# A change to a kernel

A Trainium2 kernel in Tile for eight cores. Each change is traced through the code before it is run; then its result is given, and at the end why.

## The inputs

From the reference program:

~~~python
kernel_name = 'mk_adj_resnorm_d2_adj_r2_a782b7'
_drawn_inputs = setup_float32
def setup_float32(seed: int=0):
    np.random.seed(seed)
    _w = jnp.asarray
    def _rec_inputs():
        import jax
        import jax.numpy as jnp
        _gk = jax.random.key(0)
        x = -0.0002928 + 1 * jax.random.normal(jax.random.fold_in(_gk, 1), (2048, 512), jnp.float32)
        _a = jax.random.bernoulli(jax.random.fold_in(_gk, 2), 0.00390625, (2048, 2048))
        _af = _a.astype(jnp.float32)
        adj = _af
        return (x, adj)
    x, adj = _rec_inputs()
    def _L0_gnn_setup():
        import jax, jax.numpy as jnp
        import numpy as np
        N = 2048
        D_IN = 512
        H = 16
        DH = D_IN // H
        ALPHA = 0.2
        MASK_VAL = -65500.0
        key = jax.random.key(0)
        ks = jax.random.split(key, 7)
        x = jax.random.normal(ks[0], (N, D_IN), dtype=jnp.float32)
        adj = jax.random.randint(ks[1], (N, N), 0, 2).astype(jnp.float32)
        s = 1.0 / np.sqrt(D_IN)
        W_seq = jax.random.normal(ks[2], (D_IN, D_IN), dtype=jnp.float32) * s
        a1 = jax.random.normal(ks[3], (DH,), dtype=jnp.float32) / np.sqrt(DH)
        a2 = jax.random.normal(ks[4], (DH,), dtype=jnp.float32) / np.sqrt(DH)
        W_out = jax.random.normal(ks[5], (D_IN, D_IN), dtype=jnp.float32) * s
        b_out = jax.random.normal(ks[6], (D_IN,), dtype=jnp.float32) * 0.01
        return {'x': x, 'adj': adj, 'W_seq': W_seq, 'a1': a1, 'a2': a2, 'W_out': W_out, 'b_out': b_out}
    _L0_gnn_all = _L0_gnn_setup()
    _L0_gnn_in = {k: v for k, v in _L0_gnn_all.items() if k in ('W_seq', 'a1', 'a2', 'W_out', 'b_out')}
    del _L0_gnn_all
    def _L1_gnn_setup():
        import jax, jax.numpy as jnp
        import numpy as np
        N = 4096
        D = 512
        def adjacent_mat(adj):
            adj = adj + jnp.eye(adj.shape[0], dtype=adj.dtype)
            deg = jnp.sum(adj, axis=1)
            dinv = jnp.where(deg > 0, deg ** (-0.5), 0.0).astype(adj.dtype)
            return dinv[:, None] * adj * dinv[None, :]
        key = jax.random.key(0)
        k1, k2 = jax.random.split(key)
        x = jax.random.normal(k1, (N, D), dtype=jnp.float32)
        Coefficient2 = 1e-08 * jnp.ones((N, N), dtype=jnp.float32)
        A = jax.random.uniform(k2, (N, N), dtype=jnp.float32)
        return {'x': x, 'Coefficient2': Coefficient2, 'A': A}
    _L1_gnn_all = _L1_gnn_setup()
    _L1_gnn_in = {k: v for k, v in _L1_gnn_all.items() if k in ()}
    del _L1_gnn_all
    return {'x': x, 'adj': adj, 'L0_gnn_W_seq': _L0_gnn_in['W_seq'], 'L0_gnn_a1': _L0_gnn_in['a1'], 'L0_gnn_a2': _L0_gnn_in['a2'], 'L0_gnn_W_out': _L0_gnn_in['W_out'], 'L0_gnn_b_out': _L0_gnn_in['b_out']}
def setup_float32(seed=0):
    import zlib
    import numpy as np
    out = dict(_drawn_inputs(seed))
    spreads = {}
    factors = {}
    for name, (base, spread) in spreads.items():
        noise = np.random.default_rng([zlib.crc32(name.encode()), seed]).standard_normal(out[name].shape)
        drawn = base * np.exp(spread * noise) if base else spread * noise
        out[name] = jnp.asarray(drawn.astype(out[name].dtype))
    for name, factor in factors.items():
        out[name] = (out[name] * factor).astype(out[name].dtype)
    return out
def setup_inputs():
    return {k: jnp.asarray(v).astype(jnp.bfloat16) for k, v in setup_float32(0).items()}
~~~

## The kernel

This version passes the check below.

~~~python
from contextlib import ExitStack
from concourse import mybir
import concourse.bass as bass
from concourse.masks import make_identity
from concourse.replica_groups import get_cc_xor_peer_info
BF = mybir.dt.bfloat16
F32 = mybir.dt.float32
ALU = mybir.AluOpType
ACTF = mybir.ActivationFunctionType
AX = mybir.AxisListType
N, D, H, DH = 2048, 512, 16, 32
R = 256
JT = 16
HE = 9
HA = H - HE
NP = 4
HV = DH + 1
VW = H * HV
HW = HE * HV + 1
FW = VW + 2 * H
GROUPS = [list(range(8))]
LN_EPS = 1e-5
CLAMP = 24.5
S2MAX = 30.0
FAR = 1048576.0
ITILES = ((0, 96), (96, 96), (192, 64))
NC = 4
CW = D // NC
def input_shard_spec():
    return {}
def kernel(tc, ins, outs):
    nc = tc.nc
    x_in, adj = ins["x"], ins["adj"]
    w_in, a1_in, a2_in = ins["L0_gnn_W_seq"], ins["L0_gnn_a1"], ins["L0_gnn_a2"]
    wo_in, b_in = ins["L0_gnn_W_out"], ins["L0_gnn_b_out"]
    out = outs[0]
    with ExitStack() as ctx:
        cst = ctx.enter_context(tc.tile_pool(name="cst", bufs=1))
        wk = ctx.enter_context(tc.tile_pool(name="wk", bufs=2))
        ps = ctx.enter_context(tc.tile_pool(name="ps", bufs=5, space=bass.MemoryType.PSUM))
        ap_ = ctx.enter_context(tc.tile_pool(name="ap_", bufs=1, space=bass.MemoryType.PSUM))
        sh = ctx.enter_context(tc.tile_pool(name="sh", bufs=1))
        big = ctx.enter_context(tc.tile_pool(name="big", bufs=2))
        ctx.enter_context(tc.manual_schedule())
        V, A, G, P = nc.vector, nc.scalar, nc.gpsimd, nc.tensor
        def bank(shape, dt, name):
            return ps.tile(shape, dt, name=name, tag="bank")
        def held(i, shape, dt, name):
            return ap_.tile(shape, dt, name=name, tag=f"att{i}")
        x_sb = cst.tile([128, 2, D], BF, name="x_sb")
        w_sb = cst.tile([128, 4, D], BF, name="w_sb")
        wo_sb = cst.tile([128, 4, D], BF, name="wo_sb")
        ar = cst.tile([128, 3, N], BF, name="ar")
        ac = cst.tile([128, JT, R], BF, name="ac")
        a12 = cst.tile([128, 2, DH], BF, name="a12")
        b_bc = cst.tile([128, D], BF, name="b_bc")
        A.dma_start(a12[:, 0, :], a1_in[:].partition_broadcast(128))
        A.dma_start(a12[:, 1, :], a2_in[:].partition_broadcast(128))
        for i in range(2):
            nc.sync.dma_start(w_sb[:, 2 * i:2 * i + 2], w_in.rearrange("(k p) f -> p k f", p=128)[:, 2 * i:2 * i + 2])
        pid = nc.sync.partition_id()
        nc.sync.dma_start(x_sb[:], x_in[bass.ds(pid * R, R), :].rearrange("(t p) f -> p t f", p=128))
        for q, (lo, n) in enumerate(ITILES):
            nc.sync.dma_start(ar[0:n, q, :], adj[bass.ds(pid * R + lo, n), :])
        zero = cst.tile([128, 512], BF, name="zero")
        V.memset(zero[:], 0.0)
        warm = bank([128, 512], F32, "warm")
        def keep_warm(n):
            for _ in range(n):
                P.matmul(warm[:], zero[:, 0:128], zero[:], start=True, stop=True)
        keep_warm(8)
        tiny = cst.tile([128, 1], F32, name="tiny")
        A.activation(tiny[:], zero[:, 0:1], ACTF.Exp)
        ident = cst.tile([128, 128], BF, name="ident")
        make_identity(nc, ident[:])
        ident2 = cst.tile([128, 128], BF, name="ident2")
        ones = cst.tile([128, 128], BF, name="ones")
        V.memset(ones[:], 1.0)
        mhalf = cst.tile([128, 2], F32, name="mhalf")
        V.memset(mhalf[:], -0.5)
        wa = cst.tile([128, 4, 112], BF, name="wa")
        V.memset(wa[:], 0.0)
        mr = sh.tile([128, 3, N], BF, name="mr", tag="b")
        V.memset(mr[64:96, 2, :], 0.0)
        V.tensor_scalar(out=ident2[:], in0=ident[:], scalar1=2.0, scalar2=None, op0=ALU.mult)
        dg = cst.tile([128, 3, HE, 96], BF, name="dg")
        G.memset(dg[64:96, 2], 0.0)
        G.memset(dg[96:112], -1.0)
        G.affine_select(out=dg[96:112].rearrange("p q h i -> p q h i"), in_=dg[96:112], compare_op=ALU.is_equal, fill=0.0, base=0,
                        pattern=[[0, 3], [-1, HE], [0, 96]], channel_multiplier=1)
        dm = cst.tile([128, DH], BF, name="dm")
        bm = cst.tile([128, 4], BF, name="bm")
        with nc.allow_low_precision("sums of an identity"):
            V.tensor_reduce(out=dm[:], in_=ident[:].rearrange("p (g d) -> p d g", d=DH), axis=AX.X, op=ALU.add)
            V.tensor_reduce(out=bm[:], in_=ident[:].rearrange("p (g d) -> p g d", d=DH), axis=AX.X, op=ALU.add)
        ad = cst.tile([128, 2, DH], BF, name="ad")
        V.tensor_tensor(out=ad[:], in0=a12[:], in1=dm[:].unsqueeze(1).to_broadcast([128, 2, DH]), op=ALU.mult)
        acol = cst.tile([128, 2], F32, name="acol")
        V.tensor_reduce(out=acol[:], in_=ad[:], axis=AX.X, op=ALU.add)
        blk = cst.tile([128, 2, 4], BF, name="blk")
        V.tensor_tensor(out=blk[:], in0=acol[:].unsqueeze(2).to_broadcast([128, 2, 4]), in1=bm[:].unsqueeze(1).to_broadcast([128, 2, 4]), op=ALU.mult)
        wT = cst.tile([128, 4, D], BF, name="wT")
        pw = [bank([128, 2, D], BF, f"pw{i}") for i in range(2)]
        for k in range(4):
            for c in range(4):
                P.transpose(pw[c // 2][:, c % 2, k * 128:(k + 1) * 128], w_sb[:, k, c * 128:(c + 1) * 128], ident[:])
        A.copy(wT[:, 0:2], pw[0][:])
        V.tensor_copy(wT[:, 2:4], pw[1][:])
        xT = cst.tile([128, 4, R], BF, name="xT")
        px = bank([128, 2, 4, 128], BF, "px")
        for t in range(2):
            for k in range(4):
                P.transpose(px[:, t, k, :], x_sb[:, t, k * 128:(k + 1) * 128], ident[:])
        for t in range(2):
            V.tensor_copy(xT[:, :, t * 128:(t + 1) * 128], px[:, t])
        pwa = bank([128, 4, 4, 2, 4], F32, "pwa")
        for k in range(4):
            for c in range(4):
                P.matmul(pwa[:, k, c], wT[:, c, k * 128:(k + 1) * 128], blk[:], start=True, stop=True, skip_group_check=True)
        V.tensor_copy(wa[:, :, 96:112].rearrange("p k (c g) -> p k c g", g=4), pwa[:, :, :, 1, :])
        s1w = cst.tile([128, 4, H], BF, name="s1w")
        A.copy(s1w[:].rearrange("p k (c g) -> p k c g", g=4), pwa[:, :, :, 0, :])
        A.copy(wa[:, :, 0:HA], s1w[:, :, HE:H])
        A.copy(wa[:, :, HA:H], s1w[:, :, 0:HE])
        seq = [held(t, [128, D], F32, f"seq{t}") for t in range(2)]
        sc = held(2, [128, 2, H], F32, "sc")
        def project(t):
            for k in range(4):
                P.matmul(seq[t][:], xT[:, k, t * 128:(t + 1) * 128], w_sb[:, k, :], start=(k == 0), stop=(k == 3))
        project(0)
        for t in range(2):
            for k in range(4):
                P.matmul(sc[:, t, :], xT[:, k, t * 128:(t + 1) * 128], wa[:, k, 96:112], start=(k == 0), stop=(k == 3), skip_group_check=True)
        sT_ps = bank([112, R], F32, "sT_ps")
        for k in range(4):
            P.matmul(sT_ps[:], wa[:, k, :], xT[:, k, :], start=(k == 0), stop=(k == 3))
        pc = bank([128, 3, HE], F32, "pc")
        for q, (lo, n) in enumerate(ITILES):
            for k in range(4):
                P.matmul(pc[0:n, q, :], xT[:, k, lo:lo + n], wa[:, k, HA:H], start=(k == 0), stop=(k == 3), skip_group_check=True)
        project(1)
        rm = cst.tile([128, 3], F32, name="rm")
        V.memset(rm[:], 1.0)
        rd_ = cst.tile([128, 3, 96], BF, name="rd_")
        ec = cst.tile([128, 3, HE], F32, name="ec")
        eb = cst.tile([128, 3, HE], BF, name="eb")
        def row_max(q):
            n = ITILES[q][1]
            V.tensor_scalar(out=mr[0:n, q, :], in0=ar[0:n, q, :], scalar1=-3e38, scalar2=None, op0=ALU.max, op1=ALU.max, accum_out=rm[0:n, q:q + 1])
        def row_mask(q):
            n = ITILES[q][1]
            V.tensor_scalar(out=mr[0:n, q, :], in0=ar[0:n, q, :], scalar1=rm[0:n, q:q + 1], scalar2=None, op0=ALU.is_equal)
        arT = cst.tile([128, JT, R], BF, name="arT")
        mT = cst.tile([128, JT, R], BF, name="mT")
        rmb = cst.tile([128, R], BF, name="rmb")
        ebc = cst.tile([128, HA, R], BF, name="ebc")
        def transpose_group(j4):
            pm = bank([128, 4, R], BF, "pm")
            for q, (lo, n) in enumerate(ITILES):
                for g in range(4):
                    jb = j4 * 4 + g
                    P.transpose(pm[:, g, lo:lo + n], ar[0:n, q, jb * 128:(jb + 1) * 128], ident[0:n, 0:n])
            A.copy(arT[:, j4 * 4:j4 * 4 + 4, :], pm[:])
        def mask_group(j4):
            V.tensor_tensor(out=mT[:, j4 * 4:j4 * 4 + 4, :], in0=arT[:, j4 * 4:j4 * 4 + 4, :], in1=rmb[:].unsqueeze(1).to_broadcast([128, 4, R]), op=ALU.is_equal)
        row_max(0)
        rT = cst.tile([128, R], BF, name="rT")
        s1c = cst.tile([HA, R], F32, name="s1c")
        eT = cst.tile([HA, R], BF, name="eT")
        mine_f = cst.tile([128, 2, FW // 2], F32, name="mine_f")
        every_f = sh.tile([128, 2, 8, FW // 2], F32, name="every_f", tag="a")
        mine = mine_f[:].bitcast(BF)
        every = every_f[:].bitcast(BF)
        mv = mine[:, :, 0:VW].rearrange("p t (h c) -> p t h c", c=HV)
        e1 = cst.tile([128, 2, H], F32, name="e1")
        rb = cst.tile([128, 2, H], BF, name="rb")
        mine2 = cst.tile([128, 2, HW], BF, name="mine2")
        every2 = cst.tile([128, 2, 8, HW], BF, name="every2")
        s2m = cst.tile([128, 2], F32, name="s2m")
        s2q = cst.tile([128, H], F32, name="s2q")
        less = cst.tile([1, 1], BF, name="less")
        V.memset(less[:], -float(N))
        with tc.collective(replica_groups=GROUPS, shared_outs=[mr[96:112, q] for q in range(3)] + [t_[:, t] for t_ in (every_f, every2) for t in range(2)], sems=5) as cc:
            A.activation(e1[:], sc[:], ACTF.Exp)
            A.activation(rT[96:112], sT_ps[96:112], ACTF.Exp, scale=-0.8)
            rinc = 0
            for q in range(3):
                rinc += cc.remote_dma_broadcast_einops(mr[96:112, q].rearrange("p (r i) -> p r i", r=8), rT[96:112], remote_sem=cc.sems[2], repeat="R p f -> S p R f")
            cc.wait_inc(cc.sems[2], rinc, acquire=[mr[96:112, q] for q in range(3)])
            A.activation(rb[:], sc[:], ACTF.Exp, scale=-0.8)
            A.copy(mine_f[:, :, VW // 2:], rb[:])
            A.copy(mv[:, :, :, DH:HV], e1[:].unsqueeze(3))
            V.tensor_scalar(out=s1c[:], in0=sT_ps[0:HA], scalar1=0.8, scalar2=CLAMP, op0=ALU.mult, op1=ALU.min)
            for q, (lo, n) in enumerate(ITILES):
                V.tensor_scalar(out=ec[0:n, q], in0=pc[0:n, q, :], scalar1=0.8, scalar2=CLAMP, op0=ALU.mult, op1=ALU.min)
            for q, (lo, n) in enumerate(ITILES):
                A.activation(eb[0:n, q], ec[0:n, q], ACTF.Exp)
            A.activation(eT[:], s1c[:], ACTF.Exp)
            for t in range(2):
                V.tensor_tensor(out=mv[:, t, :, 0:DH], in0=seq[t][:].rearrange("p (h d) -> p h d", d=DH),
                                in1=e1[:, t].unsqueeze(2).to_broadcast([128, H, DH]), op=ALU.mult)
                inc = cc.remote_dma_broadcast_einops(every_f[:, t], mine_f[:, t], remote_sem=cc.sems[t], repeat="R p f -> S p R f")
                cc.wait_inc(cc.sems[t], inc, acquire=[every_f[:, t]])
                if t == 0:
                    row_max(1)
            for q, (lo, n) in enumerate(ITILES):
                G.affine_select(out=dg[0:n, q, :, 0:n], in_=eb[0:n, q].unsqueeze(2).to_broadcast([n, HE, n]), compare_op=ALU.is_equal,
                                fill=0.0, base=0, pattern=[[0, HE], [-1, n]], channel_multiplier=1)
            for t in range(2):
                A.activation(s2q[:], sc[:, t, :], ACTF.Square, accum_out=s2m[:, t:t + 1])
            G.tensor_scalar(out=s2m[:], in0=s2m[:], scalar1=S2MAX * S2MAX, scalar2=FAR, op0=ALU.is_gt, op1=ALU.mult)
            G.tensor_scalar(out=mine2[:, :, HE * HV:], in0=s2m[:].unsqueeze(2).to_broadcast([128, 2, HW - HE * HV]), scalar1=1.0, scalar2=None, op0=ALU.add)
            for t in range(2):
                G.tensor_tensor(out=mine2[:, t, 0:HE * HV].rearrange("p (h c) -> p h c", c=HV), in0=mv[:, t, 0:HE, :], in1=rb[:, t, 0:HE].unsqueeze(2).to_broadcast([128, HE, HV]), op=ALU.mult)
                inc = cc.remote_dma_broadcast_einops(every2[:, t], mine2[:, t], remote_sem=cc.sems[3 + t], repeat="R p f -> S p R f")
                cc.wait_inc(cc.sems[3 + t], inc, acquire=[every2[:, t]])
        row_max(2)
        row_mask(0)
        row_mask(1)
        row_mask(2)
        att = [held(i, [128, 512], F32, f"att{i}") for i in range(3)]
        transpose_group(0)
        for h in range(0, HA, 2):
            w = min(2, HA - h)
            pe = bank([128, 2, R], F32, "pe")
            for g in range(w):
                P.matmul(pe[:, g, :], ident[0:HA, h + g:h + g + 1].to_broadcast([HA, 128]), eT[:], start=True, stop=True)
            A.copy(ebc[:, h:h + w, :], pe[:, 0:w, :])
        for q, (lo, n) in enumerate(ITILES):
            A.activation(rd_[0:n, q, 0:n], ident[0:n, 0:n], ACTF.Copy, scale=rm[0:n, q:q + 1])
        for i in range(3):
            P.matmul(att[i][:], ident[:], zero[:], start=True, stop=False, skip_group_check=True)
        def spread_max():
            prm = bank([128, R], F32, "prm")
            for q, (lo, n) in enumerate(ITILES):
                P.matmul(prm[:, lo:lo + n], ones[0:n, :], rd_[0:n, q, 0:n], start=True, stop=True, skip_group_check=True)
            V.tensor_copy(rmb[:], prm[:])
            mask_group(0)
        def acc(t, h):
            p = h + HA - 1 if h < HE else h - HE
            return att[t][:, p * HV:(p + 1) * HV] if h < 15 else att[2][:, t * HV:(t + 1) * HV]
        pp = [None] * JT
        LATE = [[], [], [0], [1], [2, 3]] + [[s - 1] for s in range(5, JT - 1)] + [[JT - 2, JT - 1]]
        def where(s):
            t_, r_ = s // 8, s % 8
            return t_, r_, 2 * r_ + t_
        def masks(s, q):
            lo, n = ITILES[q]
            jb = where(s)[2]
            cuts = (0, 5, HE) if n == 96 else (0, 8, HE)
            for h0, h1 in zip(cuts, cuts[1:]):
                pm = bank([128, 512], F32, "pmask")
                P.matmul(pm[:, 0:(h1 - h0) * n], mr[0:112, q, jb * 128:(jb + 1) * 128], dg[0:112, q, h0:h1, 0:n], start=True, stop=True)
                A.activation(pp[s][:, h0:h1, lo:lo + n], pm[:, 0:(h1 - h0) * n].rearrange("p (h i) -> p h i", i=n), ACTF.Relu)
        def others(s):
            t_, r_, jb = where(s)
            u = big.tile([128, HA, R], BF, name="u")
            cut = H - (2 if s in (0, JT - 1) else NP)
            for h in list(range(cut, H)) + list(range(HE, cut)):
                V.tensor_scalar(out=u[:, h - HE, :], in0=ebc[:, h - HE, :], scalar1=every_f[:, t_, r_, VW // 2 + h:VW // 2 + h + 1], scalar2=None, op0=ALU.max)
            for lo, hi, eng in ((cut, H, G), (HE, cut, V)):
                eng.tensor_tensor(out=pp[s][:, lo:hi, :], in0=u[:, lo - HE:hi - HE, :],
                                  in1=mT[:, jb, :].unsqueeze(1).to_broadcast([128, hi - lo, R]), op=ALU.mult)
        def av(s, t, heads):
            t_, r_, jb = where(s)
            for h in heads:
                P.matmul(acc(t, h), pp[s][:, h, t * 128:(t + 1) * 128], every[:, t_, r_, h * HV:(h + 1) * HV], start=False, stop=(s == JT - 1), skip_group_check=True)
        def av2(s, t):
            P.matmul(att[t][:, (HA - 1) * HV:15 * HV + 1], mT[:, where(s)[2], t * 128:(t + 1) * 128], every2[:, s // 8, s % 8, 0:HE * HV + 1], start=False, stop=False, skip_group_check=True)
        sT = ac
        far = cst.tile([128, 1], F32, name="far")
        far_s = cst.tile([128, 3], BF, name="far_s")
        small = cst.tile([1, R], BF, name="small")
        flag = cst.tile([1, 1], mybir.dt.int32, name="flag")
        pf = []
        def far_rows():
            V.tensor_tensor(out=small[:], in0=rmb[0:1, :], in1=rmb[0:1, :], op=ALU.mult)
            V.tensor_scalar(out=small[:], in0=small[:], scalar1=0.25, scalar2=None, op0=ALU.is_lt)
            for t in range(2):
                P.matmul(att[t][:, 15 * HV:15 * HV + 1], small[:, t * 128:(t + 1) * 128], less[:], start=False, stop=False, skip_group_check=True)
            V.tensor_reduce(out=far[:], in_=every2[:, :, :, HE * HV:HE * HV + 1], axis=AX.XYZ, op=ALU.max)
            V.tensor_scalar(out=far_s[:, 2:3], in0=far[:], scalar1=2.0, scalar2=None, op0=ALU.is_gt)
        def far_b():
            for t in range(2):
                V.tensor_scalar(out=far_s[:, t:t + 1], in0=att[t][:, 15 * HV:15 * HV + 1], scalar1=-0.5, scalar2=None, op0=ALU.is_lt)
        def far_c():
            pf.append(bank([1, 1], F32, "pf"))
            for i in range(3):
                P.matmul(pf[0][:], far_s[:, i:i + 1], ones[:, 0:1], start=(i == 0), stop=(i == 2))
        def sym(j0, j1, eng):
            eng.tensor_tensor(out=sT[:, j0:j1], in0=arT[:, j0:j1], in1=ac[:, j0:j1], op=ALU.add)
        pp[0] = big.tile([128, H, R], BF, name="p")
        masks(0, 0)
        masks(0, 1)
        spread_max()
        masks(0, 2)
        others(0)
        transpose_group(1)
        pp[1] = big.tile([128, H, R], BF, name="p")
        masks(1, 0)
        masks(1, 1)
        for s in range(JT):
            if 0 < s < JT - 1:
                pp[s + 1] = big.tile([128, H, R], BF, name="p")
                masks(s + 1, 0)
            if s == JT - 1:
                for t in range(2):
                    for sl in LATE[s]:
                        av2(sl, t)
                far_b()
                far_c()
                V.tensor_copy(flag[:], pf[0][:])
            for t in range(2):
                av(s, t, range(HE, H))
            if 0 < s < JT - 1:
                masks(s + 1, 1)
            for t in range(2):
                if t == 1 and s + 1 < JT:
                    masks(s + 1, 2)
                for sl in LATE[s] if s < JT - 1 else []:
                    av2(sl, t)
                av(s, t, range(HE))
            if s in (0, 1):
                transpose_group(2 + s)
            if s + 1 < JT:
                others(s + 1)
            if s == 2:
                V.memset(ac[0:1, 0, 0:2], 0.0)
                nc.sync.dma_start(ac[:], adj[:, bass.ds(pid * R, R)].rearrange("(k p) i -> p k i", p=128))
                for dst, src, n in ((0, HE * DH, (15 - HE) * DH), ((15 - HE) * DH, 0, HE * DH), (15 * DH, 15 * DH, DH)):
                    while n:
                        m = min(n, 128 - dst % 128)
                        nc.sync.dma_start(wo_sb[dst % 128:dst % 128 + m, dst // 128, :], wo_in[src:src + m, :])
                        dst, src, n = dst + m, src + m, n - m
                nc.sync.dma_start(b_bc[:], b_in[:].partition_broadcast(128))
            if s in (0, 2, 4):
                mask_group(1 + s // 2)
            if s == JT - 2:
                far_rows()
            if s in (6, 8, 10, 12):
                sym(2 * s - 12, 2 * s - 8, V)
        nfar = nc.values_load(flag[0:1, 0:1], min_val=0, max_val=1024)
        hb = cst.tile([128, 2, D], BF, name="hb")
        hT = cst.tile([128, 4, R], BF, name="hT")
        with tc.If(nfar > 0):
            vall = every_f[:].bitcast(BF).rearrange("p t r f -> p (t r f)")[:, 0:JT * VW].rearrange("p (j h c) -> p j h c", h=H, c=HV)
            s2T = every2[:].bitcast(F32).rearrange("p t r f -> p (t r f)")[0:H, 0:N]
            e = mr[:].bitcast(F32).rearrange("p q f -> p (q f)")[:, 0:N]
            am = ar[:].bitcast(F32).rearrange("p q f -> p (q f)")[:, 0:N]
            ad_n = ar[:].rearrange("p q f -> p (q f)")[:, 2 * N:3 * N]
            pn, pT = pp[JT - 1][:].rearrange("p h i -> p (h i)")[:, 0:N], pp[JT - 1][:].rearrange("p h i -> p (h i)")[:, N:2 * N].rearrange("p (j i) -> p j i", i=128)
            nd = cst.tile([128, 2 * H, HV], F32, name="nd")
            xb, xbT = hb[:, 0], hT[:, :, 0:128]
            s1s = cst.tile([128, 2 * H], F32, name="s1s")
            idf = cst.tile([H, H], F32, name="idf")
            sel = cst.tile([H, 128], F32, name="sel")
            mx = cst.tile([128, 1], F32, name="mx")
            V.tensor_copy(idf[:], ident[0:H, 0:H])
            V.memset(vall[:, :, :, DH:HV], 1.0)
            ps1 = bank([128, 2, H], F32, "ps1")
            for t in range(2):
                for k in range(4):
                    P.matmul(ps1[:, t, :], xT[:, k, t * 128:(t + 1) * 128], s1w[:, k, :], start=(k == 0), stop=(k == 3), skip_group_check=True)
            V.tensor_copy(s1s[:], ps1[:].rearrange("p t h -> p (t h)"))
            with tc.For_i(0, JT, 1) as j:
                nc.sync.dma_start(xb, x_in[bass.ds(j * 128, 128), :])
                pxb = bank([128, 4, 128], BF, "pxb")
                for k in range(4):
                    P.transpose(pxb[:, k, :], xb[:, k * 128:(k + 1) * 128], ident[:])
                V.tensor_copy(xbT, pxb[:])
                pv = bank([128, D], F32, "pv")
                ps2 = bank([H, 128], F32, "ps2")
                for k in range(4):
                    P.matmul(pv[:], xbT[:, k, :], w_sb[:, k, :], start=(k == 0), stop=(k == 3))
                for k in range(4):
                    P.matmul(ps2[:], wa[:, k, 96:112], xbT[:, k, :], start=(k == 0), stop=(k == 3))
                V.tensor_copy(vall[:, bass.ds(j, 1), :, 0:DH], pv[:].rearrange("p (o h d) -> p o h d", o=1, d=DH))
                V.tensor_copy(s2T[:, bass.ds(j * 128, 128)], ps2[:])
            with tc.For_i(0, 2, 1) as t:
                nc.sync.dma_start(ad_n, adj[bass.ds(pid * R + t * 128, 128), :])
                V.tensor_scalar(out=am, in0=ad_n, scalar1=1.0, scalar2=65500.0, op0=ALU.subtract, op1=ALU.mult)
                with tc.For_i(0, H, 1) as h:
                    V.tensor_copy(sel[:], idf[:, bass.ds(h, 1)].to_broadcast([H, 128]))
                    for c in range(4):
                        pe = bank([128, 512], F32, "pe")
                        P.matmul(pe[:], sel[:], s2T[:, c * 512:(c + 1) * 512], start=True, stop=True)
                        V.tensor_scalar(out=e[:, c * 512:(c + 1) * 512], in0=pe[:], scalar1=s1s[:, bass.ds(t * H + h, 1)], scalar2=None, op0=ALU.add)
                    V.scalar_tensor_tensor(out=e, in0=e, scalar=0.2, in1=e, op0=ALU.mult, op1=ALU.max)
                    V.tensor_tensor(out=e, in0=e, in1=am, op=ALU.add)
                    V.tensor_reduce(out=mx[:], in_=e, axis=AX.X, op=ALU.max)
                    V.tensor_scalar(out=mx[:], in0=mx[:], scalar1=-1.0, scalar2=None, op0=ALU.mult)
                    A.activation(pn, e, ACTF.Exp, bias=mx[:])
                    for g in range(2):
                        ppT = bank([128, 8, 128], BF, "ppT")
                        for i in range(8):
                            P.transpose(ppT[:, i, :], pn[:, (8 * g + i) * 128:(8 * g + i + 1) * 128], ident[:])
                        V.tensor_copy(pT[:, 8 * g:8 * g + 8, :], ppT[:])
                    po = bank([128, HV], F32, "po")
                    for jb in range(JT):
                        P.matmul(po[:], pT[:, jb, :], vall[:, jb, bass.ds(h, 1), :].rearrange("p o c -> p (o c)"), start=(jb == 0), stop=(jb == JT - 1))
                    V.tensor_copy(nd[:, bass.ds(t * H + h, 1), :], po[:].unsqueeze(1))
            for t in range(2):
                for h0, n, dst in ((HE, 15 - HE, att[t][:, 0:(15 - HE) * HV]), (0, HE, att[t][:, (15 - HE) * HV:15 * HV]), (15, 1, att[2][:, t * HV:(t + 1) * HV])):
                    V.tensor_copy(dst.rearrange("p (h c) -> p h c", c=HV), nd[:, t * H + h0:t * H + h0 + n, :])
        dgr = bank([128, 2], F32, "dgr")
        def degree(t):
            for jb in range(JT):
                P.matmul(dgr[:, t:t + 1], sT[:, jb, t * 128:(t + 1) * 128], ones[:, 0:1], start=(jb == 0), stop=(jb == JT - 1), skip_group_check=True)
        def norm_stats(st):
            mv_ = wk.tile([128, 2], F32, name="mv_")
            V.bn_aggr(out=mv_[:], in_=st[:].rearrange("p c s -> p (c s)"))
            rstd = wk.tile([128, 1], F32, name="rstd")
            rs = wk.tile([128, 1], F32, name="rs")
            V.tensor_scalar(out=rs[:], in0=mv_[:, 1:2], scalar1=LN_EPS, scalar2=None, op0=ALU.add)
            G.tensor_tensor(out=rstd[:], in0=rs[:], in1=mhalf[:, 0:1], op=ALU.pow)
            return mv_[:, 0:1], rstd[:]
        xs = cst.tile([128, 2, D], BF, name="xs")
        deg = cst.tile([128, 2], F32, name="deg")
        pos = cst.tile([128, 2], F32, name="pos")
        dinv = cst.tile([128, 2], F32, name="dinv")
        hdinv = cst.tile([128, 2], F32, name="hdinv")
        ph = [bank([128, 4, 128], BF, f"ph{t}") for t in range(2)]
        ys = [[bank([128, 256], F32, f"y0{c}") for c in range(2)], None]
        recs = [wk.tile([128, 15], F32, name="rec") for _ in range(2)]
        rec2 = wk.tile([128, 2], F32, name="rec2")
        hv = [att[t][:, 0:15 * HV].rearrange("p (h c) -> p h c", c=HV) for t in range(2)]
        hv2 = att[2][:, 0:2 * HV].rearrange("p (t c) -> p t c", c=HV)
        for t in range(2):
            V.reciprocal(recs[t][:].unsqueeze(2), hv[t][:, :, DH:HV])
            if t == 0:
                V.reciprocal(rec2[:].unsqueeze(2), hv2[:, :, DH:HV])
            V.tensor_tensor(out=hb[:, t, 0:15 * DH].rearrange("p (h d) -> p h d", d=DH), in0=hv[t][:, :, 0:DH],
                            in1=recs[t][:].unsqueeze(2).to_broadcast([128, 15, DH]), op=ALU.mult)
            if t == 0:
                V.tensor_tensor(out=hb[:, :, 15 * DH:D], in0=hv2[:, :, 0:DH], in1=rec2[:].unsqueeze(2).to_broadcast([128, 2, DH]), op=ALU.mult)
        def hidden_t(t):
            for k in range(4):
                P.transpose(ph[t][:, k, :], hb[:, t, k * 128:(k + 1) * 128], ident[:])
            A.copy(hT[:, :, t * 128:(t + 1) * 128], ph[t][:])
        HALF = (slice(0, 256), slice(256, 512))
        def bias(t):
            for c, f in enumerate(HALF):
                P.matmul(ys[t][c][:], ident[:], b_bc[:, f], start=True, stop=False)
        def project_out(t):
            for c, f in enumerate(HALF):
                for k in range(4):
                    P.matmul(ys[t][c][:], hT[:, k, t * 128:(t + 1) * 128], wo_sb[:, k, f], start=False, stop=(k == 3))
        bias(0)
        degree(0)
        degree(1)
        hidden_t(0)
        hidden_t(1)
        project_out(0)
        ys[1] = [held(c, [128, 256], F32, f"y1{c}") for c in range(2)]
        bias(1)
        project_out(1)
        V.tensor_scalar(out=deg[:], in0=dgr[:], scalar1=0.5, scalar2=1.0, op0=ALU.mult, op1=ALU.add)
        V.tensor_scalar(out=pos[:], in0=deg[:], scalar1=0.0, scalar2=None, op0=ALU.is_gt)
        V.tensor_scalar(out=deg[:], in0=deg[:], scalar1=1e-30, scalar2=None, op0=ALU.max)
        G.tensor_tensor(out=dinv[:], in0=deg[:], in1=mhalf[:], op=ALU.pow)
        warm = bank([128, 512], F32, "warm2")
        keep_warm(12)
        zp = [bank([128, D], F32, f"zp{it}") for it in range(2)]
        for it in range(2):
            P.matmul(zp[it][:], ident[:], zero[:], start=True, stop=False, skip_group_check=True)
        xa = sh.tile([128, 2, 8, D], BF, name="xa", tag="a")
        qq = [wk.tile([128, D], F32, name="qq") for _ in range(2)]
        tn = [wk.tile([128, D], F32, name="tn") for _ in range(2)]
        x1 = cst.tile([128, 2, D], BF, name="x1")
        xd = cst.tile([128, 2, D], BF, name="xd")
        stat = [None, None]
        def elu_exp(t):
            for c, f in enumerate(HALF):
                A.activation(tn[t][:, f], ys[t][c][:], ACTF.Exp)
        def elu_max(t):
            for c, f in enumerate(HALF):
                V.scalar_tensor_tensor(out=qq[t][:, f], in0=ys[t][c][:], scalar=0.0, in1=x_sb[:, t, f], op0=ALU.max, op1=ALU.add)
        def elu_min(t):
            st = wk.tile([128, 2, 6], F32, name="st")
            for f in HALF:
                V.scalar_tensor_tensor(out=qq[t][:, f], in0=tn[t][:, f], scalar=1.0, in1=qq[t][:, f], op0=ALU.min, op1=ALU.add)
            for c, f in enumerate(HALF):
                V.bn_stats(out=st[:, c], in_=qq[t][:, f])
            stat[t] = norm_stats(st)
        def centre(t):
            nb = wk.tile([128, 1], F32, name="nb")
            V.tensor_scalar(out=tn[t][:], in0=qq[t][:], scalar1=stat[t][0], scalar2=dinv[:, t:t + 1], op0=ALU.subtract, op1=ALU.mult)
            return nb
        with tc.collective(replica_groups=GROUPS, shared_outs=[xa[:, t, :, f] for t in range(2) for f in HALF], sems=4) as cc:
            def send(t):
                for c, f in enumerate(HALF):
                    V.tensor_scalar(out=xs[:, t, f], in0=tn[t][:, f], scalar1=stat[t][1], scalar2=None, op0=ALU.mult)
                    inc = cc.remote_dma_broadcast_einops(xa[:, t, :, f], xs[:, t, f], remote_sem=cc.sems[2 * t + c], repeat="R p f -> S p R f")
                    cc.wait_inc(cc.sems[2 * t + c], inc, acquire=[xa[:, t, :, f]])
            def first_norm(t, nb):
                V.scalar_tensor_tensor(out=nb[:], in0=stat[t][0], scalar=-1.0, in1=stat[t][1], op0=ALU.mult, op1=ALU.mult)
                A.activation(x1[:, t, :], qq[t][:], ACTF.Identity, bias=nb[:], scale=stat[t][1])
            for t in range(2):
                elu_exp(t)
            V.tensor_tensor(out=dinv[:], in0=dinv[:], in1=pos[:], op=ALU.mult)
            V.tensor_scalar(out=hdinv[:], in0=dinv[:], scalar1=0.5, scalar2=None, op0=ALU.mult)
            elu_max(0)
            elu_min(0)
            nb = centre(0)
            send(0)
            elu_max(1)
            elu_min(1)
            first_norm(0, nb)
            nb = centre(1)
            send(1)
            first_norm(1, nb)
        for t in range(2):
            V.tensor_scalar(out=xd[:, t, :], in0=xs[:, t, :], scalar1=dinv[:, t:t + 1], scalar2=None, op0=ALU.mult)
        z = cst.tile([128, NC, 2, CW], BF, name="z")
        za = sh.tile([128, NC, 8, 2, CW], BF, name="za", tag="b")
        def gemm1(t, it, f, last):
            for r in range(8):
                P.matmul(zp[it][:, f], sT[:, 2 * r + t, it * 128:(it + 1) * 128], xa[:, t, r, f], start=False, stop=(last and r == 7), skip_group_check=True)
        yps = [[held(0, [128, 256], F32, "yp00"), held(1, [128, 256], F32, "yp01")], [held(2, [128, 256], F32, "yp10"), bank([128, 256], F32, "yp11")]]
        def residual(t):
            for c, f in enumerate(HALF):
                P.matmul(yps[t][c][:], ident[:], x1[:, t, f], start=True, stop=False, skip_group_check=True)
        residual(0)
        for f in HALF:
            for it in range(2):
                gemm1(0, it, f, False)
        residual(1)
        with tc.collective(replica_groups=GROUPS, shared_outs=[za[:, c] for c in range(NC)], sems=NC) as cc:
            for c in range(NC):
                f = slice(c * CW, (c + 1) * CW)
                for it in range(2):
                    gemm1(1, it, f, True)
                    V.scalar_tensor_tensor(out=z[:, c, it, :], in0=zp[it][:, f], scalar=hdinv[:, it:it + 1], in1=xd[:, it, f], op0=ALU.mult, op1=ALU.add)
                inc = cc.remote_dma_broadcast_einops(za[:, c], z[:, c], remote_sem=cc.sems[c], repeat="R p t f -> S p R t f")
                cc.wait_inc(cc.sems[c], inc, acquire=[za[:, c]])
        o = cst.tile([128, 2, D], BF, name="o")
        oa = sh.tile([128, 2, 8, D], BF, name="oa", tag="a")
        def gemm2(t, c):
            f = slice(c % 2 * CW, (c % 2 + 1) * CW)
            for jb in range(JT):
                P.matmul(yps[t][c // 2][:, f], arT[:, jb, t * 128:(t + 1) * 128], za[:, c, jb // 2, jb % 2, :],
                         start=False, stop=(jb == JT - 1), skip_group_check=True)
        ov = out.rearrange("(r t p) f -> p t r f", t=2, p=128)
        PIECES = ((slice(0, D),), HALF)
        with tc.collective(replica_groups=GROUPS, shared_outs=[oa[:, t, :, f] for t in range(2) for f in PIECES[t]], sems=3) as cc:
            sts = [wk.tile([128, 2, 6], F32, name="st") for _ in range(2)]
            def second_norm(t):
                mean, rstd = norm_stats(sts[t])
                for c, f in enumerate(HALF):
                    V.tensor_scalar(out=o[:, t, f], in0=yps[t][c][:], scalar1=mean, scalar2=rstd, op0=ALU.subtract, op1=ALU.mult)
                for arm in tc.SwitchCoreId([mybir.EngineType.Pool], n=128):
                    rank = arm.logical % 8
                    if not rank and not t:
                        cc.wait_entry_barrier(synchronizes=[oa[:, u, :, f] for u in range(2) for f in PIECES[u]])
                    for c, f in enumerate(PIECES[t]):
                        sem = cc.sems[t + c]
                        if rank:
                            to = get_cc_xor_peer_info(arm.logical, rank, node_id_4=arm.node_id_4)
                            cc.remote_dma(oa[:, t, rank, f], o[:, t, f], remote_sem=sem, pid=to.peer_pid,
                                          routing_id=to.peer_routing_id, dma_engine_mask=to.peer_dma_mask)
                        else:
                            inc = sum(bin(get_cc_xor_peer_info(arm.logical + k, k, node_id_4=arm.node_id_4).peer_dma_mask).count("1") for k in range(1, 8))
                            cc.wait_inc(sem, inc, acquire=[oa[:, t, :, f]])
            for t, c in ((0, 0), (0, 1), (1, 0), (0, 2), (0, 3), (1, 1), (1, 2), (1, 3)):
                gemm2(t, c)
                if c % 2:
                    V.bn_stats(out=sts[t][:, c // 2], in_=yps[t][c // 2][:])
                if c == 3:
                    second_norm(t)
            with tc.If(pid < 1):
                for t in range(2):
                    nc.sync.dma_start(ov[:, t, 0], o[:, t])
                    for f in PIECES[t]:
                        nc.sync.dma_start(ov[:, t, 1:, f], oa[:, t, 1:, f])
~~~

## The check

Each version is built for the chip and then run in the instruction-level simulator with its race detector on. The run must end, and the outputs must be finite and agree with the reference within bounds. A version can fail by a data race, a semaphore race, a deadlock, NaN or inf, wrong values, a read of memory that it has not written, or a refusal by the build. The simulator fills memory that was never written with NaN and refuses most reads of bytes that still belong to an earlier tile. Tile gives a tile its slot at its first write; tiles of one tag take their slots in the order in which the code first writes them, while other ready work may be reordered; a deadlock over slots is found when the kernel is built. The race detector takes semaphore waits and drains, with what follows from them, as order. Queue order serves between TensorE's matmuls and transposes, except in the row-tile case below; on another engine it does not order a compute instruction's write after an earlier compute instruction's read, whatever the distance. It also counts as data races, when nothing orders them, two engines on one PSUM bank and 32-partition quadrant, reads included; two matmuls from different row tiles of one tiling mode into one bank and quadrant; and two Pool instructions in which different Q7 cores both read or both write the same 16 partitions, the cores being counted from each operand's start partition. A wait on an engine's compute instruction covers its earlier compute instructions. Most reads of SBUF or PSUM bytes last written under another tensor's name are refused, padding included.

## Change 1, to the kernel above

~~~diff
--- before.py
+++ after.py
@@ -339,6 +339,12 @@
                 far_rows()
             if s in (6, 8, 10, 12):
                 sym(2 * s - 12, 2 * s - 8, V)
+        dgr = bank([128, 2], F32, "dgr")
+        def degree(t):
+            for jb in range(JT):
+                P.matmul(dgr[:, t:t + 1], sT[:, jb, t * 128:(t + 1) * 128], ones[:, 0:1], start=(jb == 0), stop=(jb == JT - 1), skip_group_check=True)
+        for t in range(2):
+            degree(t)
         nfar = nc.values_load(flag[0:1, 0:1], min_val=0, max_val=1024)
         hb = cst.tile([128, 2, D], BF, name="hb")
         hT = cst.tile([128, 4, R], BF, name="hT")
@@ -402,10 +408,6 @@
             for t in range(2):
                 for h0, n, dst in ((HE, 15 - HE, att[t][:, 0:(15 - HE) * HV]), (0, HE, att[t][:, (15 - HE) * HV:15 * HV]), (15, 1, att[2][:, t * HV:(t + 1) * HV])):
                     V.tensor_copy(dst.rearrange("p (h c) -> p h c", c=HV), nd[:, t * H + h0:t * H + h0 + n, :])
-        dgr = bank([128, 2], F32, "dgr")
-        def degree(t):
-            for jb in range(JT):
-                P.matmul(dgr[:, t:t + 1], sT[:, jb, t * 128:(t + 1) * 128], ones[:, 0:1], start=(jb == 0), stop=(jb == JT - 1), skip_group_check=True)
         def norm_stats(st):
             mv_ = wk.tile([128, 2], F32, name="mv_")
             V.bn_aggr(out=mv_[:], in_=st[:].rearrange("p c s -> p (c s)"))
@@ -446,12 +448,10 @@
                 for k in range(4):
                     P.matmul(ys[t][c][:], hT[:, k, t * 128:(t + 1) * 128], wo_sb[:, k, f], start=False, stop=(k == 3))
         bias(0)
-        degree(0)
-        degree(1)
         hidden_t(0)
+        ys[1] = [held(c, [128, 256], F32, f"y1{c}") for c in range(2)]
         hidden_t(1)
         project_out(0)
-        ys[1] = [held(c, [128, 256], F32, f"y1{c}") for c in range(2)]
         bias(1)
         project_out(1)
         V.tensor_scalar(out=deg[:], in0=dgr[:], scalar1=0.5, scalar2=1.0, op0=ALU.mult, op1=ALU.add)
@@ -459,7 +459,7 @@
         V.tensor_scalar(out=deg[:], in0=deg[:], scalar1=1e-30, scalar2=None, op0=ALU.max)
         G.tensor_tensor(out=dinv[:], in0=deg[:], in1=mhalf[:], op=ALU.pow)
         warm = bank([128, 512], F32, "warm2")
-        keep_warm(12)
+        keep_warm(16)
         zp = [bank([128, D], F32, f"zp{it}") for it in range(2)]
         for it in range(2):
             P.matmul(zp[it][:], ident[:], zero[:], start=True, stop=False, skip_group_check=True)
@@ -503,9 +503,9 @@
             elu_min(0)
             nb = centre(0)
             send(0)
+            first_norm(0, nb)
             elu_max(1)
             elu_min(1)
-            first_norm(0, nb)
             nb = centre(1)
             send(1)
             first_norm(1, nb)
@@ -541,19 +541,21 @@
                 P.matmul(yps[t][c // 2][:, f], arT[:, jb, t * 128:(t + 1) * 128], za[:, c, jb // 2, jb % 2, :],
                          start=False, stop=(jb == JT - 1), skip_group_check=True)
         ov = out.rearrange("(r t p) f -> p t r f", t=2, p=128)
-        PIECES = ((slice(0, D),), HALF)
-        with tc.collective(replica_groups=GROUPS, shared_outs=[oa[:, t, :, f] for t in range(2) for f in PIECES[t]], sems=3) as cc:
+        PIECES = (HALF, HALF)
+        with tc.collective(replica_groups=GROUPS, shared_outs=[oa[:, t, :, f] for t in range(2) for f in PIECES[t]], sems=4) as cc:
             sts = [wk.tile([128, 2, 6], F32, name="st") for _ in range(2)]
             def second_norm(t):
                 mean, rstd = norm_stats(sts[t])
                 for c, f in enumerate(HALF):
-                    V.tensor_scalar(out=o[:, t, f], in0=yps[t][c][:], scalar1=mean, scalar2=rstd, op0=ALU.subtract, op1=ALU.mult)
+                    V.tensor_scalar(out=qq[t][:, f], in0=yps[t][c][:], scalar1=mean, scalar2=None, op0=ALU.subtract)
+                V.tensor_scalar(out=o[:, t, HALF[0]], in0=qq[t][:, HALF[0]], scalar1=rstd, scalar2=None, op0=ALU.mult)
+                A.activation(o[:, t, HALF[1]], qq[t][:, HALF[1]], ACTF.Copy, scale=rstd)
                 for arm in tc.SwitchCoreId([mybir.EngineType.Pool], n=128):
                     rank = arm.logical % 8
                     if not rank and not t:
                         cc.wait_entry_barrier(synchronizes=[oa[:, u, :, f] for u in range(2) for f in PIECES[u]])
                     for c, f in enumerate(PIECES[t]):
-                        sem = cc.sems[t + c]
+                        sem = cc.sems[2 * t + c]
                         if rank:
                             to = get_cc_xor_peer_info(arm.logical, rank, node_id_4=arm.node_id_4)
                             cc.remote_dma(oa[:, t, rank, f], o[:, t, f], remote_sem=sem, pid=to.peer_pid,
@@ -561,7 +563,7 @@
                         else:
                             inc = sum(bin(get_cc_xor_peer_info(arm.logical + k, k, node_id_4=arm.node_id_4).peer_dma_mask).count("1") for k in range(1, 8))
                             cc.wait_inc(sem, inc, acquire=[oa[:, t, :, f]])
-            for t, c in ((0, 0), (0, 1), (1, 0), (0, 2), (0, 3), (1, 1), (1, 2), (1, 3)):
+            for t, c in ((0, 0), (0, 1), (0, 2), (0, 3), (1, 0), (1, 1), (1, 2), (1, 3)):
                 gemm2(t, c)
                 if c % 2:
                     V.bn_stats(out=sts[t][:, c // 2], in_=yps[t][c // 2][:])
~~~

### Trace

1. The diff, hunk by hunk.
 - `dgr` (tag "bank") and `degree` move above `nc.values_load`, with both calls there. They read `sT` (= `ac`) and `ones`.
 - The old definition, after the `tc.If`, goes.
 - The two old calls go, and the `ys[1] = [held(...)]` line moves above `hidden_t(1)`.
 - `keep_warm(12)` becomes 16, in "warm2".
 - `first_norm(0, nb)` moves ahead of `elu_max(1)`.
 - `PIECES` becomes `(HALF, HALF)`, with `sems=4`.
 - `second_norm` writes `qq[t]`, then `o` half 0 on V and half 1 on A.
 - The semaphore index becomes `2 * t + c`.
 - The `gemm2` order becomes all of t=0, then all of t=1.

2. Does `degree` now read an unfinished `sT`? `sym(2 * s - 12, 2 * s - 8, V)` runs at s=6 for blocks 0–3, at 8 for 4–7, at 10 for 8–11 and at 12 for 12–15. The new matmuls come after s=15, so all 16 blocks were traced as written. The `ac` load is issued at s=2. Tile orders the DMA, the V add and the PE read. This closes.

3. Are the two columns of `dgr` disturbed by one shared bank? Column 0 gets start at jb=0 and stop at jb=15, then column 1 starts. The Trainium skill's PSUM page says a start clears bits over the bank and not the data. Column 0 has already finished, so its sums stay. The write order is the old one.

4. Who holds `dgr` through the far branch? Its reader, `V.tensor_scalar(out=deg[:], in0=dgr[:], ...)`, comes after the `tc.If`, so one of five "bank" slots stays taken. Inside, `ps1` is freed by the `s1s` copy. The j loop uses `pxb`, `pv` and `ps2`, three tiles. Each h trip writes four `pe`, two `ppT` and one `po`. Each is read by V before PE needs another one: the fifth, `ppT`, can take the slot of the first `pe`, whose V add does not depend on it. Four slots serve if slots come from the free ones, which is how Tile's allocation is described. A strict rotation would make the fifth later tile wait for `dgr`; the printed lines do not show such a rotation. A small doubt over the build remains.

5. Does the branch damage anything `degree` supplied? It rewrites `every_f`, `every2`, `mr`, `ar`, `pp[15]`, `hb`, `hT` and `att`. Neither `ac` nor `dgr` is among them.

6. After the branch, first writes are `y00`, `y01`, `ph0`, `ph1`, with `dgr` still live: five slots. `warm2` is the next and needs one back. The `ph` tiles end at the two `A.copy` lines in `hidden_t`, and `dgr` ends at the V line above. Neither depends on a later PE instruction. `zp0` and `zp1` use the following free ones. For `y00`, the readers `elu_exp(0)` and `elu_max(0)` need `project_out(0)`, already issued. No cycle over slots appears here.

7. Does moving `ys[1]` overlap the att readers? The slot comes at the first write, in `bias(1)`, which stays after `project_out(0)`. The `hv` reads end in `hb`, and Tile makes the new tile wait for them. Nothing changes in that order. Sixteen warm matmuls, each start and stop on zeros, only lengthen the PE stream.

8. `first_norm(0, nb)` reads `stat[0]` and `qq[0]`, both written by `elu_min(0)`. Its `nb` is first written there, and the second `nb` is written after `centre(1)`, two slots. `mv_`, `rs` and `rstd` have two buffers; the third set comes in `second_norm(0)`, after the last readers of the first. On A, the activation follows the four `elu_exp` activations, whose results V already consumed for t=0. Closed.

9. Is `qq[t]` safe to overwrite? Its tiles are still the only two of the tag, F32 [128, 512]. The last earlier readers are `centre(t)` on V and the Identity activation on A. The A read feeds `x1`, then `residual(t)` on PE into `yps[t]`, then `gemm2`, then V's `bn_stats`: V waits at the end of that chain. For V's own earlier read, `rstd` comes from G after a V result and V waits for it in earlier norms, which covers the older V read. The rewrite is therefore ordered.

10. Operands of the new lines: V reads one PSUM input with an fp32 scalar and writes SBUF. V then scales SBUF to bf16. A uses `ACTF.Copy` with `scale=rstd`, the form `rd_` already uses with `rm`. The ScalarE page allows a per-partition scale. `rstd` is written by G, and Tile makes both V and A wait. The formula (y − mean)·rstd is unchanged.

11. The PSUM banks in the tail: `yps[0][0]`, `yps[0][1]`, `yps[1][0]`, `yps[1][1]` are four tiles, so four banks. For (0,1), V reads `yps[0][0]` while PE moves to `yps[0][1]`. `second_norm(0)` reads t=0 banks while PE fills t=1. Column slices (c % 2) were opened by `residual` and no gemm2 starts again. Each (t, c) pair occurs once; `bn_stats` comes at c=1 and 3, after both columns. No collision.

12. Semaphores: t=0 gives indices 0, 1; t=1 gives 2, 3, four distinct within `sems=4`. Each wait covers seven senders of one piece, as the half pieces of t=1 did. `shared_outs` and `synchronizes` both iterate `PIECES`, so the four regions agree. The barrier wait still precedes rank 0's first `wait_inc`. The Pool send of `o[:, 0, 256:512]` depends on A now, which Tile tracks. Final stores read `oa[:, t, 1:, f]` per acquired piece and `o[:, t]` from V and A. No wait can be met by another piece.

13. Weighing: no race, wrong index or unwritten read emerged. The riskiest new access is the overwrite of `qq[t]` in `second_norm`, closed by the chain `x1` → `residual` → `gemm2` → `bn_stats`. The remaining doubt is `dgr` holding a slot across the branch, with four slots enough under free-slot allocation. A pass is forecast.

Verdict before the run: it passes the check (chance of passing: 80 in 100).

### Result

The version deadlocked.

~~~text
concourse.bass_interp.DeadlockException: Deadlock detected!
Tile ps1_1516 (needed by I-1508, BassTileConditionalBlock from kernel.py::351) is waiting for a slot of tag 'bank' of pool 'ps' (bufs=5); only 1 of that tag's slots is held (by dgr_1459), but this control-flow block can't start until as many are free as its body uses.
If the tiles on a line above must be live at the same time, raise bufs= for their tag or give some of them another tag.
Core 0, ins I-1657, InstReciprocal from kernel.py::431 deadlocked waiting for instruction I-1640, InstTensorCopy from kernel.py::410 to complete in instruction I-1657
Core 0, ins I-1657, InstReciprocal from kernel.py::431 deadlocked waiting for instruction I-1639, InstTensorCopy from kernel.py::410 to complete in instruction I-1657
Core 0, ins I-1657, InstReciprocal from kernel.py::431 deadlocked waiting for instruction I-1508, BassTileConditionalBlock from kernel.py::351 to start in instruction I-1657
Core 0, ins I-1658, InstReciprocal from kernel.py::433 deadlocked waiting for instruction I-1641, InstTensorCopy from kernel.py::410 to complete in instruction I-1658
Core 0, ins I-1658, InstReciprocal from kernel.py::433 deadlocked waiting for instruction I-1644, InstTensorCopy from kernel.py::410 to complete in instruction I-1658
Core 0, ins I-1658, InstReciprocal from kernel.py::433 deadlocked waiting for instruction I-1657, InstReciprocal from kernel.py::431 to start in instruction I-1658
Core 0, ins I-1659, InstTensorTensor from kernel.py::434 deadlocked waiting for instruction I-1542, InstMatmult from kernel.py::375 to complete in instruction I-1659
Core 0, ins I-1659, InstTensorTensor from kernel.py::434 deadlocked waiting for instruction I-1657, InstReciprocal from kernel.py::431 to complete in instruction I-1659
Core 0, ins I-1659, InstTensorTensor from kernel.py::434 deadlocked waiting for instruction I-1640, InstTensorCopy from kernel.py::410 to complete in instruction I-1659
[cut]
~~~

## Trying a fix

The message says that the block at line 351, the far branch `with tc.If(nfar > 0):`, cannot start: its first "bank" tile `ps1` waits while `dgr` holds one of five slots. The block needs as many slots free at its start as its body uses, so reuse between `pe`, `ppT` and `po` does not help; as four free slots fall short, the body is counted at five. The change wrote `dgr` before the branch, but its reader `V.tensor_scalar(out=deg[:], in0=dgr[:], ...)` stayed behind it, after reciprocals that wait for the block. The repair must end `dgr` before the branch. Five "bank" and three "att" tiles fill the eight PSUM banks, so reading it into `deg` in SBUF there keeps the early degree sums. `pf` is already read into `flag`; no other "bank" tile crosses.

~~~diff
--- before.py
+++ after.py
@@ -346,4 +346,6 @@
         for t in range(2):
             degree(t)
+        deg = cst.tile([128, 2], F32, name="deg")
+        V.tensor_scalar(out=deg[:], in0=dgr[:], scalar1=0.5, scalar2=1.0, op0=ALU.mult, op1=ALU.add)
         nfar = nc.values_load(flag[0:1, 0:1], min_val=0, max_val=1024)
         hb = cst.tile([128, 2, D], BF, name="hb")
@@ -418,5 +420,4 @@
             return mv_[:, 0:1], rstd[:]
         xs = cst.tile([128, 2, D], BF, name="xs")
-        deg = cst.tile([128, 2], F32, name="deg")
         pos = cst.tile([128, 2], F32, name="pos")
         dinv = cst.tile([128, 2], F32, name="dinv")
@@ -455,5 +456,4 @@
         bias(1)
         project_out(1)
-        V.tensor_scalar(out=deg[:], in0=dgr[:], scalar1=0.5, scalar2=1.0, op0=ALU.mult, op1=ALU.add)
         V.tensor_scalar(out=pos[:], in0=deg[:], scalar1=0.0, scalar2=None, op0=ALU.is_gt)
         V.tensor_scalar(out=deg[:], in0=deg[:], scalar1=1e-30, scalar2=None, op0=ALU.max)
~~~

The moved V line is the only reader of `dgr`, so all five slots can be free when the branch starts, as in the passing kernel. `deg` is a [128, 2] tile of its own that the branch never writes, and it adds no space. After the branch `y00`, `y01`, `ph0`, `ph1` and `warm2` fit five slots. The remaining risk lies in the tail, where the first fault hid the new `qq` writes, activation and four semaphores; their dependences look sound. Chance of passing: 88 in 100.

The patched version passed the check.

The run confirms that reading `dgr` into `deg` before the branch frees the block's start, and that the rest of the change passes; the patched version was not run on a chip. "The repair must end `dgr` before the branch" is too strong: spare columns of `att[2]`, beyond 65, would need no slot. The patch cures the fault and keeps the whole change, but V now waits for the degree sums before the branch.

## Why change 1 failed

Where no tile of a tag that the body uses holds a slot already, as with "bank" here, a control-flow block starts only when as many slots of that tag are free as its whole body uses; the rule comes from the message. The body of the `tc.If` makes eleven tiles of tag "bank", more than `bufs=5`; that the block counts for all five is inferred. In the passing kernel `dgr` was first written after the block, so it held no slot at the block's start.

On a chip. The build stops while the instructions are being ordered, so no program exists and nothing reaches a chip.

The trace in hindsight. Step 4 went wrong. It saw that "one of five "bank" slots stays taken", then argued "Four slots serve if slots come from the free ones, which is how Tile's allocation is described." It assumed that the body takes slots one at a time, as straight-line code does, and offered strict rotation as the only other reading, so the small doubt that it left pointed at the wrong rule. The printed code showed the makings of the fault: the "bank" tiles inside `with tc.If(nfar > 0):`, `bufs=5`, and a `dgr` written before and read after it. Step 13 repeats the assumption.

In step 12, "The barrier wait still precedes rank 0's first `wait_inc`" is true of the order in the code but settles little, because `cc.wait_inc` executes nothing there. It only declares the count, and the final reads of `oa` wait for it. The step's count of four indices stands, and the patched version passed with it.

To carry over. When a change makes a pooled tile live across a `tc.If` or another control-flow block that does not use it, its first write before and a read after, compare the slots left free at the block's start with what the whole body uses of that tag, not with what its instructions need one after another.
